# A change to a kernel

A Trainium2 kernel in raw Bass. Each change is traced through the code before it is run; then its result is given, and at the end why.

## The inputs

From the reference program:

~~~python
kernel_name = 'mk_xattn_ffn_d2_seqx_r4_cd0e2e'
~~~

The reference program's inputs, by name, type and shape:

~~~text
x: float32 [16, 256, 256]
itok_S_0_31: int32 [256]
ctx_1024: float32 [16, 256, 256]
mask_1x1xSxS2_fk1: float32 [1, 1, 256, 256]
L0_ffn_w_red: float32 [256, 16]
L0_ffn_wg: float32 [8, 16]
L0_ffn_W1: float32 [8, 256, 512]
L0_ffn_b1: float32 [8, 512]
L0_ffn_W2: float32 [8, 512, 256]
L0_ffn_b2: float32 [8, 256]
L1_xattn_Wq: float32 [256, 256]
L1_xattn_bq: float32 [256]
L1_xattn_Wk: float32 [256, 256]
L1_xattn_bk: float32 [256]
L1_xattn_Wv: float32 [256, 256]
L1_xattn_bv: float32 [256]
L1_xattn_Wo: float32 [256, 256]
L1_xattn_bo: float32 [256]
L1_ffn_gate_w: float32 [1024, 256]
L1_ffn_up_w: float32 [1024, 256]
L1_ffn_down_w: float32 [256, 1024]
L1_ffn_s_in: float32 [1]
L1_ffn_s_in_down: float32 [1]
~~~

## The kernel

This version passes the check below. Parts that the changes do not touch are left out, as marked.

~~~python
from contextlib import ExitStack
import numpy as np
import concourse.bass as bass
from concourse import mybir
ALU = mybir.AluOpType
ACT = mybir.ActivationFunctionType
AX = mybir.AxisListType
F32 = mybir.dt.float32
BF16 = mybir.dt.bfloat16
I32 = mybir.dt.int32
I16 = mybir.dt.int16
U32 = mybir.dt.uint32
P = 128
EPS = 1e-5
# ... lines 15 to 18 left out
class Steps:
    def __init__(self, eng, sem):
        self.eng, self.sem, self.n, self.i, self.per, self.start = eng, sem, 0, None, 0, 0
    def enter(self, i, per):
        self.i, self.per, self.start = i, per, self.n
    def leave(self, times):
        assert self.n - self.start == self.per, (self.n - self.start, self.per)
        self.n = self.start + self.per * times
        self.i = None
    def put(self, ins):
        ins.then_inc(self.sem, 1)
        self.n += 1
        return self.n
    def need(self, n=None):
        n = self.n if n is None else n
        self.eng.wait_ge(self.sem, n if self.i is None else self.i * self.per + n)
# ... lines 35 to 41 stand in the diff
    DC = D // P
    E1 = NB
    E2 = W1.shape[1]
    H2 = W1.shape[3]
    HC2 = H2 // P
    NTILE = NT // P
    GR = wgT.shape[0]
    JS = P // NB
    JU = JS // 2
    PU = P // 2
    NCH = -(-((S + E1 * (JU - 1)) // JU) // 2)
    NCH = -(-NCH // 8) * 8
    NG = NCH // 4
    NIX = NCH + 8
    ROWW = D + E2 + 4
    C_LG, C_MR, C_ID = D, D + E2, D + E2 + 2
    R2 = NT + P
# ... lines 59 to 62 left out
    HD = D // NH
# ... lines 64 to 70 left out
    XB = NB + 1
    rows_d = nc.dram_tensor("rows_by_expert", (E2 * R2 + P, ROWW), F32).ap()
    x2_d = nc.dram_tensor("x_after_ffn", (NT, D), F32).ap()
    es = ExitStack()
    with es:
        def sb(name, shape, dt=F32, stack=es):
            return stack.enter_context(nc.sbuf_tensor(name, shape, dt))
        def sem(name):
# ... lines 79 to 85 stand in the diff
        before = sb("before", [P, P])
        iota_c = sb("iota_c", [P, P])
        iota_r = sb("iota_r", [P, 1])
        iota_ri = sb("iota_ri", [P, 1], I32)
        onesb = sb("onesb", [P, P], BF16)
        beforeb = sb("beforeb", [P, P], BF16)
        jslot = sb("jslot", [P, JS, NB])
        region = sb("region", [P, E2])
# ... lines 94 to 100 stand in the diff
        WoS = sb("WoS", [P, DC, D])
# ... lines 102 to 112 left out
        ea = ExitStack()
        W1s = sb("W1s", [P, E2, DC, H2], F32, ea)
# ... lines 115 to 123 left out
        chkb = sb("chkb", [E1, P], F32, ea)
# ... lines 125 to 129 left out
        sp1 = sb("sp1", [P, 2], F32, ea)
        lmat = sb("lmat", [P, 2, P], F32, ea)
        rmat = sb("rmat", [P, 2, NIX], F32, ea)
        pm16i = sb("pm16i", [P, 1], I32, ea)
        pmS = sb("pmS", [P, 1], F32, ea)
        valid = sb("valid", [P, NIX], F32, ea)
        inv = sb("inv", [P, NIX], F32, ea)
        idxf = sb("idxf", [P, NIX], F32, ea)
        idxu = sb("idxu", [P, NIX], U32, ea)
        nid1 = sb("nid1", [P, NIX], F32, ea)
        ecmp = W2s[0:1, E2 - 2:E2].rearrange("p e c d -> p (e c d)")[:, 0:2 * NIX * E1].rearrange("p (n e) -> p n e", e=E1)
        ecf = sb("ecf", [1, 2 * NIX], F32, ea)
        eci = sb("eci", [1, 2 * NIX], I32, ea)
        wredT_s = sb("wredT_s", [GR, D], F32, ea)
# ... lines 144 to 158 stand in the diff
        amf = sb("amf", [P, 4], F32, ea)
        oh = sb("oh", [P, 4, E2], F32, ea)
        cnt = sb("cnt", [P, E2], F32, ea)
        pq = sb("pq", [P, 4, E2], F32, ea)
        pf = sb("pf", [P, 4], F32, ea)
        pi = sb("pi", [P, 2, 4], U32, ea)
        zi = sb("zi", [1, E2], I32, ea)
        nck = sb("nck", [P, 4, E2], F32, ea)
        ncki = sb("ncki", [P, E2], I32, ea)
        bcmp = sb("bcmp", [1, 2, NSX, E2], F32, ea)
        bt = sb("bt", [1, 4, NSX], F32, ea)
# ... lines 170 to 177 stand in the diff
        num = sb("num", [P, 4, E2], F32, ea)
# ... lines 179 to 203 left out
        cb = sb("cb", [P, DC, S], F32, eg)
# ... lines 205 to 236 left out
        ec.close()
# ... lines 238 to 254 stand in the diff
        s_cb, s_cxn, s_ct, s_cxt, s_ck, s_cke, s_cq, s_cqe, s_cv, s_cve = [
            sem(n) for n in ("s_cb", "s_cxn", "s_ct", "s_cxt", "s_ck", "s_cke", "s_cq", "s_cqe", "s_cv", "s_cve")]
        s_S, s_sub, s_exp, s_pT, s_pTe, s_pv, s_cn, s_cT, s_cTe, s_wo, s_fin = [
            sem(n) for n in ("s_S", "s_sub", "s_exp", "s_pT", "s_pTe", "s_pv", "s_cn", "s_cT", "s_cTe", "s_wo", "s_fin")]
        s_add = sem("s_add")
        s_cdone = sem("s_cdone")
        s_ctx, s_bnd, s_bndA, s_flag, s_vg, s_vn = [sem(n) for n in ("s_ctx", "s_bnd", "s_bndA", "s_flag", "s_vg", "s_vn")]
        n_cb, n_xn, n_ct, n_xt, n_kv, n_kb, n_q, n_qe = [sem(n) for n in ("n_cb", "n_xn", "n_ct", "n_xt", "n_kv", "n_kb", "n_q", "n_qe")]
        n_S, n_add, n_sub, n_exp, n_pT, n_pTe, n_pv = [sem(n) for n in ("n_S", "n_add", "n_sub", "n_exp", "n_pT", "n_pTe", "n_pv")]
        n_cn, n_cT, n_cTe, n_wo, n_fin = [sem(n) for n in ("n_cn", "n_cT", "n_cTe", "n_wo", "n_fin")]
# ... lines 265 to 269 left out
        s_out = sem2("s_out")
        N_CONST = 12
        block = es.enter_context(nc.Block())
        @block.sync
        def _(sp):
            def load_expert(e):
                sp.dma_start(W1s[:, bass.ds(e, 1)], W1[:, bass.ds(e, 1)]).then_inc(s_w, 16)
                sp.dma_start(W2s[:, bass.ds(e, 1)], W2[:, bass.ds(e, 1)]).then_inc(s_w, 16)
            sp.dma_start(itoki[:], itok).then_inc(s_itok, 16)
# ... lines 279 to 289 stand in the diff
            sp.dma_start(WkS[:], WkT).then_inc(s_cw, 16)
# ... lines 291 to 293 left out
            sp.dma_start(bkS[:], bk).then_inc(s_cw, 16)
# ... lines 295 to 316 stand in the diff
                    r = sp.value_load(b_row[0:1, bass.ds(g * 4 + u, 1)], min_val=0, max_val=E2 * R2)
                    sp.dma_start(row[h][:, u, :], rows_d[bass.ds(r, P), :]).then_inc(s_ld[h], 16)
# ... lines 319 to 336 left out
            with sp.Fori(0, NTILE // 4) as i:
                for k in range(2):
                    sp.wait_ge(s_y, i * 4 + (2 * k + 2))
                    sp.dma_start(out[bass.ds(i * 4 * P + 2 * k * P, 2 * P), :].rearrange("(t p) d -> p t d", p=P),
                                 yo[:, k]).then_inc(s_out[k], 16)
            for k in range(2):
                sp.wait_ge(s_out[k], 16 * (NTILE // 4) + 16)
# ... lines 344 to 407 stand in the diff
                        pool.wait_ge(s_x2, i * 8 + (h * 4 + u + 1))
                        pool.sem_inc(s_idle, 1)
                        pool.indirect_dma_start(x2_d, bass.IndirectOffsetOnAxis(ap=niU[:, h, u:u + 1], axis=0),
                                                row[h][:, u, 0:D], None, bounds_check=NT - 1,
                                                oob_is_err=False).then_inc(s_sc2[h], 16)
            pool.wait_ge(s_bnd, 1)
            pool.partition_all_reduce(boundA[:], bound[:], P, bass.bass_isa.ReduceOp.max).then_inc(s_bndA, 1)
# ... lines 415 to 421 left out
            with pool.If(narrow == 1):
# ... lines 423 to 425 left out
                def context(bt, h):
                    pool.tensor_copy(nCB[h][:], ctxs[:, bass.ds(bt, 1), :, S - KW:S].rearrange("p o c s -> p (o c) s")
                                     .unsqueeze(2).broadcast_to([P, DC, 2, KW])).then_inc(n_cb, 1)
# ... lines 429 to 433 left out
                pool.wait_ge(n_kv, NB + 2)
            with pool.Else():
# ... lines 436 to 442 stand in the diff
            pool.drain().then_inc(s_cdone, 1)
# ... lines 444 to 456 left out
        @block.scalar
        def _(act):
            act.wait_ge(s_const, N_CONST)
# ... lines 460 to 489 stand in the diff
                act.dma_start(rows_d[bass.ds(r, P), :], zeros[:]).then_inc(s_zd, 16)
            act.activation(tscr[:], tscr[:], ACT.Gelu)
            def scores_rows(g, h):
                act.wait_ge(s_dl, g + 1)
                act.activation(th[:], dl[:], ACT.Tanh, scale=0.5).then_inc(s_th, 1)
                for p in range(2):
                    act.wait_ge(s_tb, g * 2 + (p + 1))
                    act.copy(xt[h][:, 2 * p:2 * p + 2].rearrange("p u c t -> p (u c t)"), bank[p][:]).then_inc(s_xtb, 1)
# ... lines 498 to 618 left out
            with act.Fori(0, NTILE // 4) as i:
                def hidden_out(u):
                    act.wait_ge(s_hT, i * 4 + (u + 1))
                    act.copy(hqT[:, u % 2].rearrange("p c t -> p (c t)"), bank[6][:].bitcast(BF16)).then_inc(s_hTe, 1)
# ... lines 623 to 626 left out
                for u in range(4):
# ... lines 628 to 684 stand in the diff
                    for v in range(u + 1):
                        pe.matmul(bank[7][:, u * E2:(u + 1) * E2], (beforeb if v == u else onesb)[:], ohb[:, v, :],
                                  start=v == 0, stop=v == u)
# ... lines 688 to 706 stand in the diff
                pe.wait_ge(s_xb, g * 4 + 4)
                for p in range(2):
# ... lines 709 to 715 stand in the diff
                for h in range(2):
# ... lines 717 to 719 left out
                    def up(u):
                        ex = expert(u)
# ... lines 722 to 734 left out
                    def down(u):
                        ex = expert(u)
# ... lines 737 to 990 left out
        def _(v):
            st = Steps(v, s_v)
            tt, ts, red = v.tensor_tensor, v.tensor_scalar, v.tensor_reduce
            def bc(ap, n):
# ... lines 995 to 1021 stand in the diff
            st.link(tt(posq[:], posq[:], ohs[:], ALU.mult))
            st.link(red(pos1[:], posq[:], AX.X, ALU.add))
# ... lines 1024 to 1027 left out
            for c in range(2):
                ts(lmat[:, c, :], jslot[:].rearrange("p j b -> p (j b)"), pos1f[:, 2 + c:3 + c], sp1[:, c:c + 1],
# ... lines 1030 to 1070 stand in the diff
                st.link(ins)
                v.sem_inc(s_idle, 1)
                for u in range(4):
                    ins = v.max_index(i8[:, u, :], m8[:, u, :], R[:, u, C_LG:C_LG + E2])
# ... lines 1075 to 1127 stand in the diff
            st.link(ts(ncki[:], ncki[:], P.bit_length() - 1, None, ALU.logical_shift_right))
# ... lines 1129 to 1142 left out
            st.link(ts(b_exp[:], bt[:, 0], float(E2 - 1), None, ALU.min))
            ts(b_row[:], bt[:, 3], float(E2 * R2), None, ALU.min).then_inc(s_btab, 1)
            v.wait_ge(s_btab, 1)
# ... lines 1146 to 1152 stand in the diff
            red(bound[:, 5:6], maskS[:], AX.XY, ALU.max, apply_absolute_value=True)
            red(mrow[:, 0, :], maskS[:, :, 0:S - KW], AX.X, ALU.max)
            st.link(red(mrow[:, 1, :], maskS[:, :, S - KW:S], AX.X, ALU.max))
            st.link(tt(mrow[:, 2, :], mrow[:, 0, :], mrow[:, 1, :], ALU.subtract))
            red(bound[:, 6:7], mrow[:, 2, :], AX.X, ALU.max).then_inc(s_bnd, 1)
            v.wait_ge(s_w, 16 * (2 * E2 + 2))
            def prepare(g, h, idx):
                R = row[h]
                v.wait_ge(s_ld[h], idx * 64 + 64)
# ... lines 1162 to 1168 stand in the diff
                v.tensor_copy(niU[:, h, :], niF[:, 1, :])
# ... lines 1170 to 1176 left out
                v.sem_inc(s_idle, 1)
            prepare(0, 0, 0)
            with v.Fori(0, NG2 // 2) as i:
                st.enter(i, 2 * 8)
                for h in range(2):
# ... lines 1182 to 1184 left out
                    def hidden(u):
                        ex = expert(u)
# ... lines 1187 to 1447 left out
            def group(g, last_results):
                rows_norm(g + 1)
                v.wait_ge(s_h, g * 4 + 4)
                scales([rows4, pair(0), pair(1)])
                rows_values()
                if last_results:
                    results(g - 1)
                values(*((hq[p][:], pair(p)[0], wraw[:, p, :], 2, NB2, 4 * NBX + 2 * NB2 * p, s_hu, s_hq) for p in range(2)))
# ... lines 1456 to 1467 left out
def kernel(x, itok_S_0_31, ctx_1024, mask_1x1xSxS2_fk1, L0_ffn_w_red, L0_ffn_wg, L0_ffn_W1, L0_ffn_b1, L0_ffn_W2,
# ... lines 1469 to 1473 left out
    A = np.asarray
    B, S, D = x.shape
    NH, HD = 16, D // 16
# ... lines 1477 to 1483 left out
    bv[:, 0:HD] = A(L1_xattn_bv).reshape(NH, HD)
    FF = L1_ffn_gate_w.shape[0]
    arrays = {
# ... lines 1487 to 1492 stand in the diff
        "W1": c(A(L0_ffn_W1).reshape(8, D // P, P, -1).transpose(2, 0, 1, 3)),
        "b1": c(A(L0_ffn_b1)),
        "W2": c(A(L0_ffn_W2).reshape(8, -1, P, D).transpose(2, 0, 1, 3)),
# ... lines 1496 to 1517 left out
~~~

## The check

Each version is built for the chip and then run in the instruction-level simulator with its race detector on. The run must end, and the outputs must be finite and agree with the reference within bounds. A version can fail by a data race, a semaphore race, a deadlock, NaN or inf, wrong values, a read of memory that it has not written, or a refusal by the build. The simulator fills memory that was never written with NaN and refuses most reads of bytes that still belong to an earlier tile.

## Change 1, to the kernel above

~~~diff
--- before.py
+++ after.py
@@ -35,7 +35,7 @@
     def link(self, ins):
         self.put(ins)
         self.need()
-def two_layers_kernel(nc, x, itok, ctxT, mask, w_redT, wgT, W1, b1, W2, b2,
+def two_layers_kernel(nc, x, itok, ctxT, ctxO, mask, w_redT, wgT, W1, b1, W2, b2,
                       WqT, bq, WkT, bk, WvT, bv, WoT, bo, gate_w, up_w, down_w, s_in, s_in_down, out):
     NT, D = x.shape
     NB, S = ctxT.shape[1], ctxT.shape[3]
@@ -79,7 +79,10 @@
             return es.enter_context(nc.semaphore(name))
         def sem2(name):
             return [sem(f"{name}{h}") for h in range(2)]
-        bank = [es.enter_context(nc.psum_tensor(f"bank{i}", [P, 512], F32)) for i in range(8)]
+        bank = [es.enter_context(nc.psum_tensor(f"bank{i}", [P, 512], F32)) for i in range(2)]
+        quad = es.enter_context(nc.psum_tensor("quad", [P, 4, 512], F32))
+        bank += [quad[:, i] for i in range(4)]
+        bank += [es.enter_context(nc.psum_tensor(f"bank{i}", [P, 512], F32)) for i in range(6, 8)]
         ident = sb("ident", [P, P])
         identb = sb("identb", [P, P], BF16)
         ones = sb("ones", [P, P])
@@ -94,7 +97,8 @@
         zeros = sb("zeros", [P, ROWW])
         epsc = sb("epsc", [P, 1])
         tscr = sb("tscr", [P, 1])
-        ctxs = sb("ctxs", [P, XB, DC, S])
+        CW = S + 2 * E2
+        ctxs = sb("ctxs", [P, XB, DC, CW])
         WqS = sb("WqS", [P, DC, D])
         WkS = sb("WkS", [P, DC, D])
         WvS = sb("WvS", [P, DC, NH * VW])
@@ -144,15 +148,18 @@
         wgT_s = sb("wgT_s", [GR, E2], F32, ea)
         wg2 = sb("wg2", [GR, E2], F32, ea)
         rnorm = sb("rnorm", [P, 2, E2], F32, ea)
-        gw = sb("gw", [P, DC, E2], F32, ea)
-        ic = sb("ic", [P, 2, 4], U32, ea)
-        xg = [sb(f"xg{h}", [P, 4, D], F32, ea) for h in range(2)]
-        row = [sb(f"row{h}", [P, 4, ROWW], F32, ea) for h in range(2)]
-        xn = [sb(f"xn{k}", [P, 4, D], F32, ea) for k in range(2)]
-        xt = [sb(f"xt{k}", [P, 4, DC, P], F32, ea) for k in range(2)]
+        wmean = sb("wmean", [GR, 2], F32, ea)
+        gwp = sb("gwp", [P, DC, 32], F32, ea)
+        xg = [sb(f"xg{h}", [P, 4, D], F32, ea) for h in range(3)]
+        row = [sb(f"row{h}", [P, 4, ROWW], F32, ea) for h in range(3)]
+        xn0 = sb("xn0", [P, 4, D], F32, ea)
+        xts = sb("xts", [P, 2, 4, DC, P], F32, ea)
+        xt = [xts[:, k] for k in range(2)]
         bst = sb("bst", [P, 2, 4, 6], F32, ea)
-        mv = sb("mv", [P, 4, 2], F32, ea)
-        rs = sb("rs", [P, 4], F32, ea)
+        mv = sb("mv", [P, 2, 4, 2], F32, ea)
+        rs = sb("rs", [P, 2, 4], F32, ea)
+        nmr = sb("nmr", [P, 2, 4], F32, ea)
+        lgt = sb("lgt", [P, 4, 2 * E2], F32, ea)
         ohb = sb("ohb", [P, 4, E2], BF16, ea)
         m8 = sb("m8", [P, 4, 8], F32, ea)
         i8 = sb("i8", [P, 4, 8], U32, ea)
@@ -170,8 +177,11 @@
         b_row = sb("b_row", [1, NSX], I32, ea)
         b_exp = sb("b_exp", [1, NSX], I32, ea)
         hid = sb("hid", [P, 4, H2], F32, ea)
-        xz = hid[:].rearrange("p u h -> p (u h)").rearrange("p (u z c t) -> p u z c t", u=4, z=2, c=DC)
+        xz = [hid[:].rearrange("p u h -> p (u h)").rearrange("p (u z c t) -> p u z c t", u=4, z=2, c=DC),
+              xts[:].rearrange("p k u c t -> p (k u c t)").rearrange("p (u z c t) -> p u z c t", u=4, z=2, c=DC)]
+        ctxN = W1s[:].rearrange("p e c h -> p (e c h)").rearrange("p (e c d) -> p e c d", e=NB, c=DC)
         hidT = sb("hidT", [P, 2, HC2, P], F32, ea)
+        gexT = hidT[:].rearrange("p k c t -> p k (c t)")
         lmx = sb("lmx", [P, 4], F32, ea)
         dl = sb("dl", [P, 4, E2], F32, ea)
         th = sb("th", [P, 4, E2], F32, ea)
@@ -238,17 +248,20 @@
         s_const, s_itok, s_w, s_gatew, s_zero0 = sem("s_const"), sem("s_itok"), sem("s_w"), sem("s_gatew"), sem("s_zero0")
         s_v, s_p = sem("s_v"), sem("s_p")
         s_pe0, s_dv0, s_sq0 = sem("s_pe0"), sem("s_dv0"), sem("s_sq0")
-        s_tab, s_ic = sem("s_tab"), sem("s_ic")
-        s_gath, s_scat = sem2("s_gath"), sem2("s_scat")
-        s_st, s_sd, s_xn, s_t, s_xt = sem2("s_st"), sem2("s_sd"), sem2("s_xn"), sem2("s_t"), sem2("s_xt")
-        s_mm, s_x1, s_lg, s_oh, s_rk, s_pos = sem("s_mm"), sem("s_x1"), sem("s_lg"), sem("s_oh"), sem("s_rk"), sem("s_pos")
+        s_tab = sem("s_tab")
+        s_gath, s_scat = [[sem(f"{n}{k}") for k in range(3)] for n in ("s_gath", "s_scat")]
+        s_st, s_sd = sem2("s_st"), sem2("s_sd")
+        s_nmr, s_xn, s_t, s_xt = sem("s_nmr"), sem("s_xn"), sem("s_t"), sem("s_xt")
+        s_ctn, s_cen, s_gw, s_gwc, s_ge1, s_get, s_ge2, s_gex, s_eci = [
+            sem(n) for n in ("s_ctn", "s_cen", "s_gw", "s_gwc", "s_ge1", "s_get", "s_ge2", "s_gex", "s_eci")]
+        s_mm, s_x1, s_oh, s_rk, s_pos = sem("s_mm"), sem("s_x1"), sem("s_oh"), sem("s_rk"), sem("s_pos")
         s_ziv, s_zd, s_btab = sem("s_ziv"), sem("s_zd"), sem("s_btab")
         s_ld, s_sc2 = sem2("s_ld"), sem2("s_sc2")
         s_dl, s_th, s_xb, s_tb, s_xtb = sem("s_dl"), sem("s_th"), sem("s_xb"), sem("s_tb"), sem("s_xtb")
         s_h1, s_hb, s_ge, s_ht, s_hte, s_o, s_ot, s_x2 = (sem("s_h1"), sem("s_hb"), sem("s_ge"), sem("s_ht"), sem("s_hte"),
                                                           sem("s_o"), sem("s_ot"), sem("s_x2"))
         s_bdone = sem("s_bdone")
-        s_free, s_idle = sem("s_free"), sem("s_idle")
+        s_idle = sem("s_idle")
         s_cw, s_kbz = sem("s_cw"), sem("s_kbz")
         s_cx = [sem(f"s_cx{k}") for k in range(NTILE // 4)]
         s_cst, s_csd = sem("s_cst"), sem("s_csd")
@@ -279,11 +292,13 @@
             sp.dma_start(wredT_s[:], w_redT).then_inc(s_gatew, 16)
             sp.dma_start(wgT_s[:], wgT).then_inc(s_gatew, 16)
             for b0 in range(0, NB, 4):
-                sp.dma_start(ctxs[:, b0:b0 + 4], ctxT[:, b0:b0 + 4]).then_inc(s_ctx, 16)
+                sp.dma_start(ctxN[:, b0:b0 + 4], ctxO[:, b0:b0 + 4]).then_inc(s_ctn, 16)
+            for b0 in range(0, NB, 4):
+                sp.dma_start(ctxs[:, b0:b0 + 4, :, 0:S], ctxT[:, b0:b0 + 4]).then_inc(s_ctx, 16)
             sp.wait_ge(s_const, N_CONST)
             sp.dma_start(rows_d[E2 * R2:E2 * R2 + P, :], zeros[:]).then_inc(s_zero0, 16)
-            for h in range(2):
-                sp.wait_ge(s_gath[h], 64)
+            for k in range(3):
+                sp.wait_ge(s_gath[k], 64)
             sp.dma_start(b1s[:], b1.rearrange("e h -> (e h)").partition_broadcast(P).rearrange("p (e h) -> p e h", e=E2)).then_inc(s_w, 16)
             sp.dma_start(b2s[:], b2.rearrange("e h -> (e h)").partition_broadcast(P).rearrange("p (e h) -> p e h", e=E2)).then_inc(s_w, 16)
             sp.dma_start(WqS[:], WqT).then_inc(s_cw, 16)
@@ -295,22 +310,18 @@
             sp.dma_start(bvS[:], bv.partition_broadcast(P)).then_inc(s_cw, 16)
             sp.dma_start(boS[:], bo.partition_broadcast(P)).then_inc(s_cw, 16)
             sp.dma_start(maskS[:], mask).then_inc(s_cw, 16)
-            for e in range(E2 - NG // 2):
+            sp.wait_ge(s_ge1, 2)
+            for e in range(E2):
+                sp.wait_ge(s_x1, 2 * e + 2)
                 load_expert(e)
-            sp.sem_inc(s_free, 2)
-            with sp.Fori(0, NG // 2) as i:
-                for h in range(2):
-                    sp.wait_ge(s_scat[h], i * 64 + 64)
-                    sp.sem_inc(s_free, 1)
-                load_expert(i + (E2 - NG // 2))
             sp.wait_ge(s_ziv, 1)
             for e in range(0, E2, 2):
                 r = sp.value_load(zi[0:1, e:e + 1], min_val=0, max_val=E2 * R2)
                 sp.dma_start(rows_d[bass.ds(r, P), :], zeros[:]).then_inc(s_zd, 16)
             sp.wait_ge(s_zero0, 16)
             sp.wait_ge(s_btab, 1)
-            for h in range(2):
-                sp.wait_ge(s_scat[h], 64 * (NG // 2))
+            for k in range(3):
+                sp.wait_ge(s_scat[k], 64 * len(range(k, NG, 3)))
             sp.wait_ge(s_zd, 16 * E2)
             def load_group(g, h):
                 for u in range(4):
@@ -344,64 +355,60 @@
         @block.gpsimd
         def _(pool):
             st = Steps(pool, s_p)
-            pool.memset(ident[:], 0.0)
-            pool.memset(ones[:], 1.0)
-            pool.memset(zeros[:], 0.0).then_inc(s_const, 1)
-            st.link(pool.memset(epsc[:], EPS))
+            pool.iota(iota_c[:], pattern=[[1, P]], base=0, channel_multiplier=0,
+                      allow_small_or_imprecise_dtypes=True).then_inc(s_const, 1)
+            st.link(pool.memset(ones[:], 1.0))
+            pool.affine_select(out=before[:], in_=ones[:], compare_op=ALU.is_gt, fill=0.0, base=0,
+                               pattern=[[1, P]], channel_multiplier=-1).then_inc(s_const, 1)
+            pool.iota(jslot[:], pattern=[[1, JS], [0, NB]], base=0, channel_multiplier=0,
+                      allow_small_or_imprecise_dtypes=True).then_inc(s_const, 1)
+            pool.iota(sp1[:], pattern=[[P, 2]], base=1, channel_multiplier=1,
+                      allow_small_or_imprecise_dtypes=True).then_inc(s_const, 1)
+            pool.iota(iota_ri[:], pattern=[[0, 1]], base=0, channel_multiplier=1).then_inc(s_const, 1)
+            st.link(pool.memset(ident[:], 0.0))
             pool.affine_select(out=ident[:], in_=ident[:], compare_op=ALU.not_equal, fill=1.0, base=0,
                                pattern=[[-1, P]], channel_multiplier=1).then_inc(s_const, 1)
-            pool.affine_select(out=before[:], in_=ones[:], compare_op=ALU.is_gt, fill=0.0, base=0,
-                               pattern=[[1, P]], channel_multiplier=-1).then_inc(s_const, 1)
-            pool.iota(iota_c[:], pattern=[[1, P]], base=0, channel_multiplier=0,
-                      allow_small_or_imprecise_dtypes=True).then_inc(s_const, 1)
+            pool.memset(epsc[:], EPS)
+            pool.memset(tscr[:], 1.0)
+            pool.memset(gwp[:], 0.0).then_inc(s_const, 1)
+            pool.memset(zeros[:], 0.0).then_inc(s_const, 1)
             pool.iota(iota_r[:], pattern=[[0, 1]], base=0, channel_multiplier=1,
-                      allow_small_or_imprecise_dtypes=True).then_inc(s_const, 1)
-            pool.iota(iota_ri[:], pattern=[[0, 1]], base=0, channel_multiplier=1).then_inc(s_const, 1)
-            pool.iota(jslot[:], pattern=[[1, JS], [0, NB]], base=0, channel_multiplier=0,
                       allow_small_or_imprecise_dtypes=True).then_inc(s_const, 1)
             pool.iota(region[:], pattern=[[R2, E2]], base=0, channel_multiplier=0,
                       allow_small_or_imprecise_dtypes=True).then_inc(s_const, 1)
-            pool.memset(tscr[:], 1.0).then_inc(s_const, 1)
-            pool.wait_ge(s_const, 9)
+            pool.wait_ge(s_const, 10)
             pool.tensor_copy(identb[:], ident[:])
             pool.tensor_copy(onesb[:], ones[:])
             pool.tensor_copy(beforeb[:], before[:]).then_inc(s_const, 1)
-            pool.iota(sp1[:], pattern=[[P, 2]], base=1, channel_multiplier=1,
-                      allow_small_or_imprecise_dtypes=True).then_inc(s_const, 1)
             st.link(pool.affine_select(out=ownh[:], in_=ones[:, 0:HG], compare_op=ALU.is_ge, fill=0.0, base=0,
                                        pattern=[[-HD, HG]], channel_multiplier=1))
             st.link(pool.affine_select(out=ownh[:], in_=ownh[:], compare_op=ALU.is_ge, fill=0.0, base=HD - 1,
                                        pattern=[[HD, HG]], channel_multiplier=-1))
+            pool.memset(hid[:], 0.0)
+            pool.memset(xts[:], 0.0)
             pool.memset(ctxs[:, NB:XB], 0.0).then_inc(s_const, 1)
-            def gather(g, h):
-                pool.tensor_copy(ic[:, h, :], idxu[:, bass.ds(g * 4, 4)]).then_inc(s_ic, 1)
-                pool.wait_ge(s_ic, g + 1)
+            def gather(g):
                 pool.sem_inc(s_idle, 1)
                 for u in range(4):
-                    pool.indirect_dma_start(xg[h][:, u, :], None, x,
-                                            bass.IndirectOffsetOnAxis(ap=ic[:, h, u:u + 1], axis=0)).then_inc(s_gath[h], 16)
-            pool.wait_ge(s_tab, 1)
-            for h in range(2):
-                gather(h, h)
-            def scatter(g, h):
+                    pool.indirect_dma_start(xg[g % 3][:, u, :], None, x,
+                                            bass.IndirectOffsetOnAxis(ap=idxu[:, 4 * g + u:4 * g + u + 1], axis=0)).then_inc(s_gath[g % 3], 16)
+            def scatter(g):
                 pool.wait_ge(s_pos, g + 1)
                 pool.sem_inc(s_idle, 1)
                 for u in range(4):
-                    pool.indirect_dma_start(rows_d, bass.IndirectOffsetOnAxis(ap=pi[:, h, u:u + 1], axis=0),
-                                            row[h][:, u, :], None, bounds_check=E2 * R2 - 1,
-                                            oob_is_err=False).then_inc(s_scat[h], 16)
-            def gather_ahead(g, h):
-                pool.wait_ge(s_x1, g * 2 + 2)
-                gather(g + 2, h)
-            gather_ahead(0, 0)
-            with pool.Fori(0, NG // 2 - 1) as i:
-                for h in range(2):
-                    gather_ahead(i * 2 + (h + 1), 1 - h)
-                    scatter(i * 2 + h, h)
-            scatter(NG - 2, 0)
-            scatter(NG - 1, 1)
-            pool.wait_ge(s_gath[0], 64 * (NG // 2) + 64)
-            pool.wait_ge(s_gath[1], 64 * (NG // 2))
+                    pool.indirect_dma_start(rows_d, bass.IndirectOffsetOnAxis(ap=pi[:, g % 2, u:u + 1], axis=0),
+                                            row[g % 3][:, u, :], None, bounds_check=E2 * R2 - 1,
+                                            oob_is_err=False).then_inc(s_scat[g % 3], 16)
+            pool.wait_ge(s_tab, 1)
+            for g in range(3):
+                gather(g)
+            for g in range(NG):
+                if g:
+                    scatter(g - 1)
+                if g + 3 < NG:
+                    pool.wait_ge(s_x1, 2 * g + 2)
+                    gather(g + 3)
+            scatter(NG - 1)
             with pool.Fori(0, NG2 // 2) as i:
                 for h in range(2):
                     for u in range(4):
@@ -436,7 +443,7 @@
                 pool.sem_inc(s_cv, 1)
                 with pool.Fori(0, NB) as b:
                     pool.wait_ge(s_cv, b + 1)
-                    pool.tensor_copy(cb[:], ctxs[:, bass.ds(b, 1), :, :].rearrange("p o c s -> p (o c) s")).then_inc(s_cb, 1)
+                    pool.tensor_copy(cb[:], ctxs[:, bass.ds(b, 1), :, 0:S].rearrange("p o c s -> p (o c) s")).then_inc(s_cb, 1)
                 pool.wait_ge(s_cv, NB + 1)
             pool.wait_ge(s_wmx, 1)
             pool.partition_all_reduce(gmx[:, 3:6], gmx[:, 0:3], P, bass.bass_isa.ReduceOp.max).then_inc(s_war, 1)
@@ -460,30 +467,43 @@
             act.activation(tscr[:], epsc[:], ACT.Sqrt)
             act.wait_ge(s_pe0, 1)
             act.activation(rnorm[:, 0, :], bank[7][:, 0:E2], ACT.Sqrt).then_inc(s_sq0, 1)
-            def evacuate(g, k):
+            act.wait_ge(s_gw, 1)
+            for c in range(DC):
+                ins = act.copy(ctxs[:, 0:NB, c, S:S + E2], gwp[:, c, 0:E2].unsqueeze(1).broadcast_to([P, NB, E2]))
+            ins.then_inc(s_gwc, 1)
+            for b in range(2):
+                act.wait_ge(s_ge1, b + 1)
+                act.copy(gexT[:, b, :], bank[4 + b]).then_inc(s_get, 1)
+            def evacuate(g):
                 for p in range(2):
-                    act.wait_ge(s_t[k], g * 2 + (p + 1))
-                    if k == 0:
-                        for z in range(2):
-                            ins = act.copy(xz[:, 2 * p:2 * p + 2, z, :, z * PU:(z + 1) * PU],
-                                           bank[p][:].rearrange("p (u c t) -> p u c t", u=2, c=DC)[..., z * PU:(z + 1) * PU])
-                        ins.then_inc(s_xt[0], 1)
-                        continue
-                    act.copy(xt[k][:, 2 * p:2 * p + 2].rearrange("p u c t -> p (u c t)"), bank[4 * k + p][:]).then_inc(s_xt[k], 1)
-            def deviations(g, k, h):
+                    act.wait_ge(s_t, g * 2 + (p + 1))
+                    for z in range(2):
+                        ins = act.copy(xz[g % 2][:, 2 * p:2 * p + 2, z, :, z * PU:(z + 1) * PU],
+                                       bank[p][:].rearrange("p (u c t) -> p u c t", u=2, c=DC)[..., z * PU:(z + 1) * PU])
+                    ins.then_inc(s_xt, 1)
+            def deviations(g, k):
                 act.wait_ge(s_st[k], g + 1)
-                var = row[h][:, :, C_MR + 1] if k else mv[:, :, 1]
+                var = row[g % 3][:, :, C_MR + 1] if k else mv[:, g % 2, :, 1]
                 act.activation(var, var, ACT.Sqrt, bias=epsc[:, 0:1]).then_inc(s_sd[k], 1)
-            act.wait_ge(s_tab, 1)
-            deviations(0, 0, 0)
-            evacuate(0, 0)
-            with act.Fori(0, NG // 2) as i:
-                for h in range(2):
-                    g = i * 2 + h
-                    deviations(g + 1, 0, 1 - h)
-                    evacuate(g + 1, 0)
-                    deviations(g, 1, h)
-                    evacuate(g, 1)
+            def normalised(g):
+                act.wait_ge(s_nmr, g + 1)
+                for u in range(4):
+                    ins = act.activation(xn0[:, u, :], xg[g % 3][:, u, :], ACT.Identity, bias=nmr[:, g % 2, u:u + 1],
+                                         scale=rs[:, g % 2, u:u + 1])
+                    if u % 2:
+                        ins.then_inc(s_xn, 1)
+            deviations(0, 0)
+            normalised(0)
+            deviations(1, 0)
+            evacuate(0)
+            normalised(1)
+            for g in range(NG):
+                if g + 1 < NG:
+                    evacuate(g + 1)
+                deviations(g, 1)
+                if g + 2 < NG:
+                    deviations(g + 2, 0)
+                    normalised(g + 2)
             act.wait_ge(s_ziv, 1)
             for e in range(1, E2, 2):
                 r = act.value_load(zi[0:1, e:e + 1], min_val=0, max_val=E2 * R2)
@@ -628,57 +648,66 @@
                     hidden_out(u)
         @block.tensor
         def _(pe):
-            pe.wait_ge(s_const, N_CONST)
+            pe.wait_ge(s_const, 2)
             pe.wait_ge(s_dv0, 1)
-            pe.matmul(bank[7][:, 0:E2], ones[0:GR, :], wg2[:], start=True, stop=True).then_inc(s_pe0, 1)
-            pe.wait_ge(s_dv0, 2)
             pe.matmul(bank[0][:, 0:E1], before[:], ohs[:, 0, :], start=True, stop=True)
             pe.matmul(bank[0][:, E1:2 * E1], before[:], ohs[:, 1, :], start=True, stop=False)
             pe.matmul(bank[0][:, E1:2 * E1], ones[:], ohs[:, 0, :], start=False, stop=True)
             for c in range(2):
                 ins = pe.matmul(bank[1][0:E1, 0:1], ohs[:, c, :], ones[:, 0:1], start=c == 0, stop=c == 1)
             ins.then_inc(s_pe0, 1)
+            pe.wait_ge(s_cen, 1)
+            pe.matmul(bank[7][:, 0:E2], ones[0:GR, :], wg2[:], start=True, stop=True).then_inc(s_pe0, 1)
+            pe.wait_ge(s_dv0, 2)
+            pe.matmul(bank[2][:, 0:E1], chkb[:], before[0:E1, 0:E1], start=True, stop=True)
+            pe.matmul(bank[2][:, E1:2 * E1], chkb[:], before[0:E1, 0:E1], start=True, stop=False)
+            pe.wait_ge(s_const, 6)
+            pe.matmul(bank[2][:, E1:2 * E1], chkb[:], ident[0:E1, 0:E1], start=False, stop=True).then_inc(s_pe0, 1)
             for c in range(DC):
                 ins = pe.matmul(bank[6][:, c * E2:(c + 1) * E2], wredT_s[:, c * P:(c + 1) * P], wgT_s[:], start=True, stop=True)
             ins.then_inc(s_pe0, 1)
             pe.wait_ge(s_dv0, 3)
-            pe.matmul(bank[2][:, 0:E1], chkb[:], before[0:E1, 0:E1], start=True, stop=True)
-            pe.matmul(bank[2][:, E1:2 * E1], chkb[:], before[0:E1, 0:E1], start=True, stop=False)
-            pe.matmul(bank[2][:, E1:2 * E1], chkb[:], ident[0:E1, 0:E1], start=False, stop=True).then_inc(s_pe0, 1)
-            pe.wait_ge(s_dv0, 4)
             for c in range(2):
                 ins = pe.matmul(bank[3][:, 0:NIX], lmat[:, c, :], rmat[:, c, :], start=c == 0, stop=c == 1)
             ins.then_inc(s_pe0, 1)
-            pe.wait_ge(s_tab, 1)
+            pe.wait_ge(s_gw, 1)
+            for b in range(2):
+                pe.wait_ge(s_ctn, 16 * (2 * b + 2))
+                for c in range(DC):
+                    for j in range(4):
+                        e = 8 * b + 2 * j
+                        ins = pe.matmul(bank[4 + b][32 * j:32 * j + 32, :], gwp[:, c, :], ctxN[:, e:e + 2, c, :],
+                                        start=c == 0, stop=c == DC - 1)
+                ins.then_inc(s_ge1, 1)
+            for b in range(2):
+                pe.wait_ge(s_get, b + 1)
+                for n in range(4):
+                    ins = pe.transpose(bank[6 + b][:, n * P:(n + 1) * P], gexT[:, b, n * P:(n + 1) * P], ident[:])
+                ins.then_inc(s_ge2, 1)
+            pe.wait_ge(s_const, N_CONST)
+            pe.wait_ge(s_eci, 1)
             pe.wait_ge(s_ctx, 16 * (NB // 4))
-            def turn(g, k):
+            pe.wait_ge(s_gwc, 1)
+            pe.wait_ge(s_gex, 1)
+            def turn(g):
                 for p in range(2):
-                    pe.wait_ge(s_xn[k], g * 4 + (2 * p + 2))
+                    pe.wait_ge(s_xn, g * 2 + (p + 1))
                     for u in range(2):
                         for c in range(DC):
-                            ins = pe.transpose(bank[4 * k + p][:, (u * DC + c) * P:(u * DC + c + 1) * P],
-                                               xn[k][:, 2 * p + u, c * P:(c + 1) * P], ident[:])
-                    ins.then_inc(s_t[k], 1)
-            def products(g):
-                for u in range(4):
-                    if u % 2 == 0:
-                        pe.wait_ge(s_xt[0], g * 2 + (u // 2 + 1))
-                    o = (u % 2) * D
+                            ins = pe.transpose(bank[p][:, (u * DC + c) * P:(u * DC + c + 1) * P],
+                                               xn0[:, 2 * p + u, c * P:(c + 1) * P], ident[:])
+                    ins.then_inc(s_t, 1)
+            def products(g, p):
+                if g:
+                    pe.wait_ge(s_x1, (g - 1) * 2 + (p + 1))
+                for u in (2 * p, 2 * p + 1):
                     for z in range(2):
-                        ex = pe.value_load(eci[0:1, bass.ds((g * 4 + u) * 2 + z, 1)], min_val=0, max_val=E1 - 1)
+                        ex = pe.value_load(eci[0:1, (g * 4 + u) * 2 + z:(g * 4 + u) * 2 + z + 1], min_val=0, max_val=E1 - 1)
                         for c in range(DC):
-                            ins = pe.matmul(bank[2 + u // 2][:, o:o + D], xz[:, u, z, c, :],
+                            ins = pe.matmul(quad[:, u, 0:CW], xz[g % 2][:, u, z, c, :],
                                             ctxs[:, bass.ds(ex, 1), c, :].rearrange("p o s -> p (o s)"),
                                             start=z + c == 0, stop=z + c == DC)
-                    if u % 2:
-                        ins.then_inc(s_mm, 1)
-            def logits(g):
-                pe.wait_ge(s_xt[1], g * 2 + 2)
-                for u in range(4):
-                    for c in range(DC):
-                        ins = pe.matmul(bank[6][:, u * E2:(u + 1) * E2], xt[1][:, u, c, :], gw[:, c, :],
-                                        start=c == 0, stop=c == DC - 1)
-                ins.then_inc(s_lg, 1)
+                ins.then_inc(s_mm, 1)
             def ranks(g):
                 pe.wait_ge(s_oh, g + 1)
                 for u in range(4):
@@ -688,19 +717,15 @@
                 for v in range(4):
                     ins = pe.matmul(bank[7][:, 4 * E2:5 * E2], onesb[:], ohb[:, v, :], start=v == 0, stop=v == 3)
                 ins.then_inc(s_rk, 1)
-            def group(g, ranks_before=True):
-                products(g)
-                if ranks_before:
+            turn(0)
+            for g in range(NG):
+                pe.wait_ge(s_xt, g * 2 + 2)
+                products(g, 0)
+                if g + 1 < NG:
+                    turn(g + 1)
+                if g:
                     ranks(g - 1)
-                turn(g + 1, 0)
-                turn(g, 1)
-                logits(g)
-            turn(0, 0)
-            group(0, False)
-            with pe.Fori(0, NG // 2 - 1) as i:
-                for h in range(2):
-                    group(i * 2 + (h + 1))
-            group(NG - 1)
+                products(g, 1)
             ranks(NG - 1)
             pe.wait_ge(s_w, 16 * (2 * E2 + 2))
             def rows_in(g, h):
@@ -709,7 +734,7 @@
                     for u in range(2):
                         for c in range(DC):
                             ins = pe.transpose(bank[p][:, (u * DC + c) * P:(u * DC + c + 1) * P],
-                                               xn[0][:, 2 * p + u, c * P:(c + 1) * P], ident[:])
+                                               xn0[:, 2 * p + u, c * P:(c + 1) * P], ident[:])
                     ins.then_inc(s_tb, 1)
             rows_in(0, 0)
             with pe.Fori(0, NG2 // 2) as i:
@@ -995,27 +1020,31 @@
                 return ap.unsqueeze(2).broadcast_to([ap.shape[0], ap.shape[1], n])
             def bm(ap, n):
                 return ap.unsqueeze(1).broadcast_to([ap.shape[0], n, ap.shape[1]])
-            v.wait_ge(s_const, N_CONST)
-            st.link(v.memset(hid[:], 0.0))
-            v.wait_ge(s_gatew, 32)
-            tt(wg2[:], wgT_s[:], wgT_s[:], ALU.mult).then_inc(s_dv0, 1)
             v.wait_ge(s_itok, 16)
             st.link(v.tensor_copy(itf[:], itoki[:]))
             st.link(ts(neg[:], itf[:], 0.0, float(E1), ALU.is_lt, ALU.mult))
             st.link(tt(itf[:], itf[:], neg[:], ALU.add))
             st.link(ts(itf[:], itf[:], 0.0, float(E1 - 1), ALU.max, ALU.min))
+            v.wait_ge(s_const, 1)
+            st.need()
             tt(ohs[:], bm(iota_c[:, 0:E1], 2), bc(itf[:], E1), ALU.is_equal).then_inc(s_dv0, 1)
-            v.wait_ge(s_pe0, 2)
+            v.wait_ge(s_gatew, 32)
+            tt(wg2[:], wgT_s[:], wgT_s[:], ALU.mult)
+            st.link(red(wmean[:, 0:1], wredT_s[:], AX.X, ALU.add))
+            st.link(ts(wmean[:, 1:2], wmean[:, 0:1], 1.0 / D, None, ALU.mult))
+            ts(wredT_s[:], wredT_s[:], wmean[:, 1:2], None, ALU.subtract).then_inc(s_cen, 1)
+            v.wait_ge(s_pe0, 1)
             st.link(ts(chki[:], bank[1][0:E1, 0:1], float(JU - 1), None, ALU.add))
             st.link(ts(chki[:], chki[:], JU.bit_length() - 1, None, ALU.logical_shift_right))
             st.link(v.tensor_copy(chkf[:], chki[:]))
+            v.wait_ge(s_const, 2)
+            st.need()
             ts(chkb[:], ones[0:E1, :], chkf[:, 0:1], None, ALU.mult).then_inc(s_dv0, 1)
-            v.wait_ge(s_sq0, 1)
-            st.link(ts(rnorm[:, 0, :], rnorm[:, 0, :], 1e-4, None, ALU.max))
-            st.link(v.reciprocal(rnorm[:, 1, :], rnorm[:, 0, :]))
+            v.wait_ge(s_const, 5)
+            st.link(ts(pm16i[:], iota_ri[:], NB - 1, None, ALU.bitwise_and))
+            st.link(v.tensor_copy(pmS[:], pm16i[:]))
+            st.link(ts(pmS[:], pmS[:], float(S), -1.0, ALU.mult, ALU.add))
             v.wait_ge(s_pe0, 3)
-            st.link(tt(gw[:], bank[6][:, 0:DC * E2].rearrange("p (c e) -> p c e", c=DC), bm(rnorm[:, 1, :], DC), ALU.mult))
-            v.wait_ge(s_pe0, 4)
             st.link(v.tensor_copy(cse[:].rearrange("p c e -> p (c e)"), bank[2][:, 0:2 * E1]))
             st.link(v.scalar_tensor_tensor(posq[:], bm(cse[:, 0, :], 2), float(JU),
                                            bank[0][:, 0:2 * E1].rearrange("p (c e) -> p c e", c=2), ALU.mult, ALU.add))
@@ -1030,41 +1059,71 @@
                    ALU.is_equal, ALU.mult)
                 ins = ts(rmat[:, c, :], iota_c[:, 0:NIX], pos1f[:, c:c + 1], None, ALU.is_equal)
             ins.then_inc(s_dv0, 1)
-            st.link(ts(pm16i[:], iota_ri[:], NB - 1, None, ALU.bitwise_and))
-            st.link(v.tensor_copy(pmS[:], pm16i[:]))
-            st.link(ts(pmS[:], pmS[:], float(S), None, ALU.mult))
+            v.wait_ge(s_sq0, 1)
+            st.link(ts(rnorm[:, 0, :], rnorm[:, 0, :], 1e-4, None, ALU.max))
+            st.link(v.reciprocal(rnorm[:, 1, :], rnorm[:, 0, :]))
+            v.wait_ge(s_pe0, 4)
+            v.wait_ge(s_const, 7)
+            st.need()
+            tt(gwp[:, :, 0:E2], bank[6][:, 0:DC * E2].rearrange("p (c e) -> p c e", c=DC), bm(rnorm[:, 1, :], DC),
+               ALU.mult).then_inc(s_gw, 1)
+            v.wait_ge(s_pe0, 5)
+            st.link(ts(idxf[:], bank[3][:, 0:NIX], 1.0, pmS[:, 0:1], ALU.max, ALU.add))
+            v.tensor_copy(idxu[:], idxf[:]).then_inc(s_tab, 1)
             st.link(tt(ecmp, bc(iota_c[0:1, 0:2 * NIX], E1), bm(cse[0:1, 1, :], 2 * NIX), ALU.is_ge))
             st.link(red(ecf[:], ecmp, AX.X, ALU.add))
-            st.link(ts(eci[:], ecf[:], float(E1 - 1), None, ALU.min))
-            v.wait_ge(s_pe0, 5)
+            ts(eci[:], ecf[:], float(E1 - 1), None, ALU.min).then_inc(s_eci, 1)
             st.link(ts(valid[:], bank[3][:, 0:NIX], 0.0, None, ALU.is_gt))
             st.link(ts(inv[:], valid[:], -FAR, FAR, ALU.mult, ALU.add))
-            st.link(ts(idxf[:], bank[3][:, 0:NIX], -1.0, 0.0, ALU.add, ALU.max))
-            st.link(ts(idxf[:], idxf[:], pmS[:, 0:1], None, ALU.add))
-            st.link(ts(nid1[:], idxf[:], 1.0, None, ALU.add))
-            st.link(v.tensor_copy(cnt[:], region[:]))
-            for h in range(2):
-                st.link(v.memset(row[h][:, :, C_ID:ROWW], 0.0))
-            v.tensor_copy(idxu[:], idxf[:]).then_inc(s_tab, 1)
-            def stats1(g, h, idx):
-                v.wait_ge(s_gath[h], idx * 64 + 64)
-                for u in range(4):
-                    ins = v.bn_stats(bst[:, 0, u, :], xg[h][:, u, :])
+            ts(nid1[:], idxf[:], 1.0, None, ALU.add)
+            v.wait_ge(s_const, 10)
+            v.tensor_copy(cnt[:], region[:])
+            for k in range(3):
+                st.link(v.memset(row[k][:, :, C_ID:ROWW], 0.0))
+            for b in range(2):
+                v.wait_ge(s_ge2, b + 1)
+                for q in range(2):
+                    ins = v.tensor_copy(ctxs[:, 8 * b + q:8 * b + q + 7:2, :, S + E2:CW],
+                                        bank[6 + b][:, 2 * q * P:(2 * q + 2) * P]
+                                        .rearrange("p (c j e) -> p j c e", c=DC, e=32)[..., 0:E2])
+            ins.then_inc(s_gex, 1)
+            def stats1(g):
+                v.wait_ge(s_gath[g % 3], 64 * (g // 3) + 64)
+                for u in range(4):
+                    ins = v.bn_stats(bst[:, 0, u, :], xg[g % 3][:, u, :])
                 st.link(ins)
                 v.sem_inc(s_idle, 1)
                 for u in range(4):
-                    ins = v.bn_aggr(mv[:, u, :], bst[:, 0, u, :])
+                    ins = v.bn_aggr(mv[:, g % 2, u, :], bst[:, 0, u, :])
                 ins.then_inc(s_st[0], 1)
-            def norm1(g, h):
+            def inverses(g):
                 v.wait_ge(s_sd[0], g + 1)
-                st.link(v.reciprocal(rs[:], mv[:, :, 1]))
-                for u in range(4):
-                    ts(xn[0][:, u, :], xg[h][:, u, :], mv[:, u, 0:1], rs[:, u:u + 1], ALU.subtract, ALU.mult).then_inc(s_xn[0], 1)
-            stats1(0, 0, 0)
-            norm1(0, 0)
-            def choice(g, R):
-                v.wait_ge(s_lg, g + 1)
-                st.link(v.tensor_copy(R[:, :, C_LG:C_LG + E2], bank[6][:, 0:4 * E2].rearrange("p (u e) -> p u e", u=4)))
+                st.link(v.reciprocal(rs[:, g % 2, :], mv[:, g % 2, :, 1]))
+                v.scalar_tensor_tensor(nmr[:, g % 2, :], mv[:, g % 2, :, 0], -1.0, rs[:, g % 2, :],
+                                       ALU.mult, ALU.mult).then_inc(s_nmr, 1)
+            def sums(g, p):
+                R = row[g % 3]
+                v.wait_ge(s_mm, g * 2 + (p + 1))
+                tt(R[:, 2 * p:2 * p + 2, 0:D], xg[g % 3][:, 2 * p:2 * p + 2, :], quad[:, 2 * p:2 * p + 2, 0:D], ALU.add)
+                v.tensor_copy(lgt[:, 2 * p:2 * p + 2, :], quad[:, 2 * p:2 * p + 2, S:CW]).then_inc(s_x1, 1)
+            def row_stats(g):
+                R = row[g % 3]
+                v.wait_ge(s_x1, g * 2 + 2)
+                for u in range(4):
+                    ins = v.bn_stats(bst[:, 1, u, :], R[:, u, 0:D])
+                st.link(ins)
+                v.sem_inc(s_idle, 1)
+                for u in range(4):
+                    ins = v.bn_aggr(R[:, u, C_MR:C_MR + 2], bst[:, 1, u, :])
+                ins.then_inc(s_st[1], 1)
+                v.tensor_copy(R[:, :, C_ID], nid1[:, 4 * g:4 * g + 4])
+                st.link(tt(lgt[:, :, 0:E2], lgt[:, :, 0:E2], bc(mv[:, g % 2, :, 1], E2), ALU.mult))
+                st.link(tt(lgt[:, :, 0:E2], lgt[:, :, 0:E2], lgt[:, :, E2:2 * E2], ALU.add))
+            def choice(g):
+                R = row[g % 3]
+                v.wait_ge(s_sd[1], g + 1)
+                st.link(v.reciprocal(R[:, :, C_MR + 1], R[:, :, C_MR + 1]))
+                st.link(tt(R[:, :, C_LG:C_LG + E2], lgt[:, :, 0:E2], bc(R[:, :, C_MR + 1], E2), ALU.mult))
                 v.sem_inc(s_idle, 1)
                 for u in range(4):
                     ins = v.max(m8[:, u, :], R[:, u, C_LG:C_LG + E2])
@@ -1075,53 +1134,33 @@
                 st.link(ins)
                 st.link(v.tensor_copy(amf[:], i8[:, :, 0]))
                 st.link(tt(oh[:], bm(iota_c[:, 0:E2], 4), bc(amf[:], E2), ALU.is_equal))
-                tt(ohb[:], oh[:], bc(valid[:, bass.ds(g * 4, 4)], E2), ALU.mult).then_inc(s_oh, 1)
-            def places(g, h):
+                tt(ohb[:], oh[:], bc(valid[:, 4 * g:4 * g + 4], E2), ALU.mult).then_inc(s_oh, 1)
+            def places(g):
                 v.wait_ge(s_rk, g + 1)
                 st.link(tt(pq[:], bank[7][:, 0:4 * E2].rearrange("p (u e) -> p u e", u=4), bm(cnt[:], 4), ALU.add))
                 st.put(tt(cnt[:], cnt[:], bank[7][:, 4 * E2:5 * E2], ALU.add))
                 st.link(tt(pq[:], pq[:], ohb[:], ALU.mult))
                 st.link(red(pf[:], pq[:], AX.X, ALU.add))
-                st.link(tt(pf[:], pf[:], inv[:, bass.ds(g * 4, 4)], ALU.add))
-                v.tensor_copy(pi[:, h, :], pf[:]).then_inc(s_pos, 1)
-            def group(g, h, gathers, before=True):
-                R = row[h]
-                if before:
-                    choice(g - 1, row[1 - h])
-                else:
-                    v.wait_ge(s_t[0], 2)
-                stats1(g + 1, 1 - h, gathers)
-                norm1(g + 1, 1 - h)
-                v.wait_ge(s_free, g + 1)
-                for p in range(2):
-                    v.wait_ge(s_mm, g * 2 + (p + 1))
-                    tt(R[:, 2 * p:2 * p + 2, 0:D], xg[h][:, 2 * p:2 * p + 2, :],
-                       bank[2 + p][:].rearrange("p (u d) -> p u d", u=2), ALU.add).then_inc(s_x1, 1)
-                v.wait_ge(s_x1, g * 2 + 2)
-                for u in range(4):
-                    ins = v.bn_stats(bst[:, 1, u, :], R[:, u, 0:D])
-                st.link(ins)
-                v.sem_inc(s_idle, 1)
-                for u in range(4):
-                    ins = v.bn_aggr(R[:, u, C_MR:C_MR + 2], bst[:, 1, u, :])
-                ins.then_inc(s_st[1], 1)
-                v.tensor_copy(R[:, :, C_ID], nid1[:, bass.ds(g * 4, 4)])
-                v.wait_ge(s_sd[1], g + 1)
-                st.link(v.reciprocal(R[:, :, C_MR + 1], R[:, :, C_MR + 1]))
-                for u in range(4):
-                    ts(xn[1][:, u, :], R[:, u, 0:D], R[:, u, C_MR:C_MR + 1], R[:, u, C_MR + 1:C_MR + 2],
-                       ALU.subtract, ALU.mult).then_inc(s_xn[1], 1)
-                if before:
-                    places(g - 1, 1 - h)
-            group(0, 0, 0, False)
-            with v.Fori(0, NG // 2 - 1) as i:
-                st.enter(i, 2 * 14)
-                for h in range(2):
-                    group(i * 2 + (h + 1), 1 - h, i + 1)
-                st.leave(NG // 2 - 1)
-            group(NG - 1, 1, NG // 2)
-            choice(NG - 1, row[1])
-            places(NG - 1, 1)
+                st.link(tt(pf[:], pf[:], inv[:, 4 * g:4 * g + 4], ALU.add))
+                v.tensor_copy(pi[:, g % 2, :], pf[:]).then_inc(s_pos, 1)
+            for g in range(2):
+                stats1(g)
+                inverses(g)
+            for g in range(NG):
+                if g >= 3:
+                    v.wait_ge(s_scat[g % 3], 64 * (g // 3))
+                sums(g, 0)
+                if g:
+                    places(g - 1)
+                sums(g, 1)
+                row_stats(g)
+                if g + 2 < NG:
+                    stats1(g + 2)
+                choice(g)
+                if g + 2 < NG:
+                    inverses(g + 2)
+            places(NG - 1)
+            v.wait_ge(s_pos, NG)
             v.tensor_copy(zi[:], cnt[0:1, :]).then_inc(s_ziv, 1)
             st.link(tt(nck[:, 0, :], cnt[:], region[:], ALU.subtract))
             st.link(ts(ncki[:], nck[:, 0, :], float(P - 1), None, ALU.add))
@@ -1146,7 +1185,7 @@
             v.wait_ge(s_cw, 16 * 9)
             st.link(ts(maskS[:], maskS[:], -1.0e9, None, ALU.mult))
             st.link(v.memset(bound[:], 0.0))
-            for n, a in enumerate((WqS[:], WkS[:], ctxs[:, 0:NB].rearrange("p b c s -> p (b c) s"))):
+            for n, a in enumerate((WqS[:], WkS[:], ctxs[:, 0:NB, :, 0:S].rearrange("p b c s -> p (b c) s"))):
                 red(bound[:, n:n + 1], a, AX.XY, ALU.max, apply_absolute_value=True)
             for n, a in enumerate((bqS[:], bkS[:])):
                 red(bound[:, 3 + n:4 + n], a, AX.X, ALU.max, apply_absolute_value=True)
@@ -1162,7 +1201,7 @@
                 st.link(red(lmx[:], R[:, :, C_LG:C_LG + E2], AX.X, ALU.max))
                 tt(dl[:], R[:, :, C_LG:C_LG + E2], bc(lmx[:], E2), ALU.subtract).then_inc(s_dl, 1)
                 for u in range(4):
-                    ts(xn[0][:, u, :], R[:, u, 0:D], R[:, u, C_MR:C_MR + 1], R[:, u, C_MR + 1:C_MR + 2],
+                    ts(xn0[:, u, :], R[:, u, 0:D], R[:, u, C_MR:C_MR + 1], R[:, u, C_MR + 1:C_MR + 2],
                        ALU.subtract, ALU.mult).then_inc(s_xb, 1)
                 st.link(ts(niF[:, 1, :], R[:, :, C_ID], 0.0, FAR, ALU.is_equal, ALU.mult))
                 st.link(v.scalar_tensor_tensor(niF[:, 1, :], R[:, :, C_ID], -1.0, niF[:, 1, :], ALU.add, ALU.add))
@@ -1487,6 +1526,7 @@
         "x": c(A(x).reshape(B * S, D)),
         "itok": c(A(itok_S_0_31).reshape(S // P, P).T),
         "ctxT": c(A(ctx_1024).transpose(2, 0, 1).reshape(D // P, P, B, S).transpose(1, 2, 0, 3)),
+        "ctxO": c(A(ctx_1024).reshape(B, S // P, P, D).transpose(2, 0, 1, 3)),
         "mask": c(A(mask_1x1xSxS2_fk1).reshape(S // P, P, S).transpose(1, 0, 2)),
         "w_redT": c(A(L0_ffn_w_red).T),
         "wgT": c(A(L0_ffn_wg).T),
~~~

### Trace

1. The hunks, in order.
   - The signature and `arrays` gain `ctxO`.
   - Banks 2 to 5 become `quad`.
   - `ctxs` rows widen to `CW = S + 2 * E2`.
   - `gw`, `ic` and `xn[1]` go. `wmean`, `gwp`, `nmr` and `lgt` come, and `xg` and `row` get three slots.
   - `xz` gets two versions, `ctxN` aliases `W1s`, and `gexT` aliases `hidT`.
   - Semaphores: `s_free`, `s_ic` and `s_lg` go. `s_ctn`, `s_cen`, `s_gw`, `s_gwc`, `s_ge1`, `s_get`, `s_ge2`, `s_gex`, `s_eci` and `s_nmr` come.
   - Sync: loads `ctxN`, gates expert loads on `s_ge1` and `s_x1`, and waits on three `s_scat`.
   - Pool: reordered constants, `gather` and `scatter` unrolled modulo 3.
   - Scalar: `normalised`, and `evacuate` for both `xz`.
   - Tensor: the gate product through `ctxN`, then `products(g, p)`.
   - Vector: reordered setup, `sums`, `row_stats`, `choice` and `places` unrolled.
   - Later reads of `ctxs` cut to `0:S`.

2. Shapes. `ohs` has two columns and `itok` is `[P, S // P]`, so S = 256. A bank holds 2·D, so D = 256 and DC = 2. NB = E1 = 16, E2 = 8, H2 = 512. NCH: (256 + 48)/4 = 76, half is 38, rounded to 40. NG = 10 and NIX = 48. CW = 272, so `quad[:, u, 0:CW]` stays in one bank. `ctxN` needs 16·2·256 = 8192 elements, and `W1s` has 8·2·512 = 8192. The SBUF total cannot be formed from the printed lines.

3. `s_const` increments: `iota_c` 1, `before` 2, `jslot` 3, `sp1` 4, `iota_ri` 5, `ident` 6, `gwp` 7, `zeros` 8, `iota_r` 9, `region` 10, `beforeb` 11, `ctxs[:, NB:XB]` 12. `N_CONST = 12` is met. Vector reads `iota_c` after 1, `ones` after 2, `iota_ri` after 5, writes `gwp` after 7 and reads `region` after 10. Each count covers its writer. The zeroing of `hid` and `xts` precedes increment 12, and Scalar waits for 12 first.

4. Is the new logit algebra right? `wredT_s` is centred over D, so x·gwc equals sd·(xn·gwc). `lgt[:, :, 0:E2]` is multiplied by `mv[..., 1]`, which holds the square root by then, since `inverses(g)` waited on `s_sd[0]`. The second block adds xn·(ctxᵀgwc), and the sum is scaled by 1/sd of the row. That matches the old normalised product.

5. PSUM in the gate product: `bank[4 + b][32 * j:32 * j + 32, :]` with `start=c == 0`. Four groups are open in one bank, each in its own quadrant. The Trainium skill's PSUM page says `first_mm` clears bits only in the quadrants written, so no group wipes another.

6. Who fills `ctxN` before that product? Sync issues, for b0 = 0, 4, 8, 12, `sp.dma_start(ctxN[:, b0:b0 + 4], ctxO[:, b0:b0 + 4]).then_inc(s_ctn, 16)`. Four DMAs go out back to back, with no wait between, for a total of 64. Tensor waits `pe.wait_ge(s_ctn, 16 * (2 * b + 2))`: 32 for b = 0, then 64 for b = 1. The value 64 needs everything. Can 32 be reached otherwise? The first pass reads `ctxN[:, e:e + 2, c, :]` for e = 0, 2, 4, 6, written by DMAs 0 and 1. DMAs 2 and 3 add to the same semaphore while in flight. For example, 12 + 12 + 4 + 4 = 32 passes the wait while both needed transfers still lack engines. The Trainium skill's DMA page states that completion is not FIFO per issuing engine, and that DMAs in flight sharing a semaphore can fill each other's counts. No other wait before the product orders these loads: `s_gw` comes from Vector, which never waits on `s_ctn`. The wait at 32 can be met by different increments, on bytes not yet landed.

7. Do other DMA counts suffer the same? `s_ctx` is awaited at its whole 64, and `s_gatew` at its whole 32. `s_gath[k]`: `gather(g + 3)` follows `s_x1` at 2g + 2, after group g was read, so each level belongs to one batch. `s_scat[k]`: `scatter(g)` follows `sums(g, ...)`, which waited for `scatter(g - 3)`. These hold.

8. `products(g, 0)` waits `s_x1` 2g − 1 and `products(g, 1)` waits 2g, so Vector has left each pair of banks. At g = 0, `s_gex`, `s_eci` and `s_get` cover banks 2 to 5. `xn0` is rewritten by `normalised(g + 2)` after `evacuate(g + 1)`, which waited for `turn(g + 1)`. `xz[g % 2]` is rewritten after `s_t` of a turn that follows `products(g - 2, 1)`. For g = 5: `sums(5, 0)`, `places(4)`, with `ranks(4)` issued before `products(5, 1)`. No cycle appears.

9. `W1s` over `ctxN`: `sp.wait_ge(s_ge1, 2)` follows both product passes. `ecmp` in `W2s` is read long before expert 6 loads at `s_x1` 14. The largest wait is 16, of 20 available.

10. The removed `s_free` also protected `pi`, which still has two slots. `places(m)` writes `pi[:, m % 2]`, whose former reader is `scatter(m - 2)`. Inside the loop `places(g - 1)` comes after the wait for `scatter(g - 3)`, which is exactly that reader. The final `places(9)` stands after the loop. The last wait, at g = 9, is `s_scat[0]` at 192, so scatters 0, 3 and 6. `scatter(7)` reads `pi[:, 1]`, which `places(9)` writes, and its completion on `s_scat[1]` is never awaited by Vector. The old wait at `s_free` 10 covered scatters 0 to 7. This is a second unordered pair, late in the phase.

11. Weighing. Two orderings are missing. The `s_ctn` wait at 32 against 64 in flight comes first in the run and is a wait that other increments can satisfy. The `pi` overwrite is a data race, but comes only at group 9. The remaining new accesses close. The forecast is a semaphore race on `s_ctn`, with a data race as the alternative if the detector takes one queue's DMAs as ordered.

Verdict before the run: it fails with a semaphore race (chance of passing: 8 in 100).

### Result

The version failed with a data race.

~~~text
PsumBankConflict: PSUM bank conflict (core 0): Activation READ(bank7) and the earlier PE WRITE(bank7) both use PSUM bank 7, partitions 0-31, and nothing orders them: the earlier instruction is PE instruction #6 and engine Activation is only synchronized with PE instructions through #5.
Prior Instruction I-1721 :  PE Matmult wait:S[s_cen]>=1 out=[dt.float32@bank7_set:[[512, 128], [1, 8]]] in=[dt.float32@wg2_set:[[8, 16], [1, 8]], dt.float32@ones_set:[[128, 16], [1, 128]]] start_tensor_calc=True stop_tensor_calc=True tile_size=(32, 128) tile_position=(0, 0)  update:S[s_pe0]++1
Current Instruction I-1073 : ACT Activation wait:S[s_pe0]>=1 out=[dt.float32@rnorm_set:[[16, 128], [1, 8]]] in=[dt.float32@bank7_set:[[512, 128], [1, 8]], 0, 1, 0] func=ActivationFunctionType.Sqrt  update:S[s_sq0]++1
~~~

## Trying a fix

The message names the read of `bank7` into `rnorm`, released by `s_pe0` at 1, and the PE write from `wg2`, PE instruction #6. The change moved the five `bank[0]` and `bank[1]` matmuls ahead of it. Their last, #5, raises `s_pe0` to 1, and the `wg2` product raises it to 2. Scalar kept `act.wait_ge(s_pe0, 1)`, so only #5 is covered. Scalar's count must be 2; Vector's 1, 3, 4 and 5 already match the new order. Moving the matmul back would undo the reordering. Two further waits fall short: `s_ctn` at 32 can be met by four loads in flight, so all 64 must be awaited, and `places(NG - 1)` must wait for `scatter(7)`, which reads `pi[:, 1]`, with `s_scat[1]` at 192.

~~~diff
--- before.py
+++ after.py
@@ -466,5 +466,5 @@
             act.wait_ge(s_const, N_CONST)
             act.activation(tscr[:], epsc[:], ACT.Sqrt)
-            act.wait_ge(s_pe0, 1)
+            act.wait_ge(s_pe0, 2)
             act.activation(rnorm[:, 0, :], bank[7][:, 0:E2], ACT.Sqrt).then_inc(s_sq0, 1)
             act.wait_ge(s_gw, 1)
@@ -673,5 +673,5 @@
             pe.wait_ge(s_gw, 1)
             for b in range(2):
-                pe.wait_ge(s_ctn, 16 * (2 * b + 2))
+                pe.wait_ge(s_ctn, 16 * (NB // 4))
                 for c in range(DC):
                     for j in range(4):
@@ -1160,4 +1160,5 @@
                 if g + 2 < NG:
                     inverses(g + 2)
+            v.wait_ge(s_scat[(NG - 3) % 3], 64 * ((NG - 3) // 3 + 1))
             places(NG - 1)
             v.wait_ge(s_pos, NG)
~~~

Count 2 is raised by the `bank7` matmul itself and depends only on `s_cen`, so Scalar's later `s_sq0` closes no cycle. The value 64 is the total of `s_ctn`. Scatters 1, 4 and 7 give 192 on `s_scat[1]`, and `scatter(7)` needs only `places(7)`, so neither wait can hang. No memory is added. What remains is a fault in later steps of this large change, or in left-out lines, hidden by the early stop. Chance of passing: 80 in 100.

The patched version passed the check.

The run confirms that the patched version passes; it was not run on a chip. `act.wait_ge(s_pe0, 2)` cures the reported fault. No run tested the other two hunks alone, and waiting for all 64 gives up overlap of the first gate pass with the last two loads. "depends only on `s_cen`" is false: Tensor also passes `s_const` and `s_dv0` first. "needs only `places(7)`" omits Pool's earlier waits, which close no cycle.

## Why change 1 failed

The deciding rule is plain ordering, as the message states it: two engines use one bank in the same partitions and nothing orders them. Before the change the `wg2` product came first on Tensor, so count 1 covered it.

A chip could be harmed too (not run): an early read takes old contents into `rnorm`, `gwp` and the logits. The Trainium skill's PSUM page adds that overlapping accesses raise `PSUM_COLLISION`.

The trace in hindsight. No step visited `s_pe0`. Step 3 recounted `s_const`, and step 7 asked only about DMA counts. The reordered increments of `s_pe0` were assumed to suit their waiters, although Scalar's hunk showed `act.wait_ge(s_pe0, 1)` as unchanged context. Step 11's "Two orderings are missing" and "The remaining new accesses close" were therefore false: this was a third.

Step 6's fault stands by the DMA page: a wait at 32 with 64 in flight. No run reported it. The patched version lacks it, since both passes wait for the full 64.

Step 10's fault also stands by the code, unreported by any run. In the patched version `places(9)` waits for 192 on `s_scat[1]`, which is the completion of scatters 1, 4 and 7, so that pair is ordered too.

To carry over. When a change reorders instructions that increment one counting semaphore, renumber every increment and recheck each waiter on every engine against it, including waits the diff shows only as unchanged context.
